# A change to a kernel

A Trainium2 kernel in raw Bass. Each change is traced through the code before it is run; then its result is given, and at the end why.

## The inputs

The reference program's inputs, by name, type and shape:

~~~text
x: float32 [100000, 128]
src: int32 [50000]
dst: int32 [50000]
edge_attr_48: float32 [50000, 48]
edge_weight: float32 [50000]
L0_gnn_W: float32 [512, 128]
L0_gnn_b: float32 [128]
L1_gnn_u: float32 [64, 16]
L1_gnn_W1: float32 [288, 256]
L1_gnn_b1: float32 [256]
L1_gnn_W2: float32 [256, 128]
L1_gnn_b2: float32 [128]
L2_gnn_Wq: float32 [128, 128]
L2_gnn_bq: float32 [128]
L2_gnn_Wk: float32 [128, 128]
L2_gnn_bk: float32 [128]
L2_gnn_Wv: float32 [128, 128]
L2_gnn_bv: float32 [128]
L2_gnn_Wskip: float32 [128, 128]
L2_gnn_bskip: float32 [128]
~~~

## The kernel

This version passes the check below. Parts that the changes do not touch are left out, as marked.

~~~python
from contextlib import ExitStack
import concourse.bass as bass
from concourse import mybir
F32 = mybir.dt.float32
BF16 = mybir.dt.bfloat16
I32 = mybir.dt.int32
I16 = mybir.dt.int16
ALU = mybir.AluOpType
ACT = mybir.ActivationFunctionType
AX = mybir.AxisListType
P = 128
T = 4
G = T * P
SL = 4
# ... lines 15 to 18 left out
FMAX = 3.4028234e38
# ... lines 20 to 25 left out
def gnn_kernel(nc, x_fm, x_rows, src_g, dst_g, dnext_g, src_flat, dst_flat, w_flat, attr_fm,
               W0, b0, u, W1, b1, W2, b2, Wq, bq, Wk, bk, Wv, bv, Ws, bs, out):
    N_PAD = x_rows.shape[0]
    E_PAD = -(-EDGES // (2 * G)) * 2 * G
    EG = E_PAD // G
    NI = -(-NODES // (SL * G))
    EI = -(-EG // SL)
    EC = E_PAD // P
# ... lines 34 to 37 left out
    HID = W1.shape[1]
    HC = HID // P
    UF = u.shape[1]
    N2 = -(-EI // 2)
    N0 = NI - EI - N2
    LF = P
    while E_PAD > P * LF:
        LF *= 2
    LB = LF.bit_length() - 1
    TB = LB + 7
    RP = E_PAD // LF
# ... lines 49 to 55 left out
    with ctx:
# ... lines 57 to 81 left out
        def S(name, s=""):
            key = f"{first_of(name)[0]}{s if by_slot(name) else ''}"
            if key not in sems:
                sems[key] = ctx.enter_context(nc.semaphore(key))
            return sems[key]
# ... lines 87 to 95 left out
        PAIRS = {p: dram("rows_" + "_".join(p), [2, E_PAD]) for p in (
            ("same", "samem"), ("last", "notlast"))}
        ROWS = {n: t[k:k + 1, :] for p, t in PAIRS.items() for k, n in enumerate(p)}
        ROWS["s_same"] = dram("row_s_same", [1, E_PAD])
        ROWS["inv"] = dram("row_inv", [1, E_PAD])
        PAY = dram("PAY", [E_PAD, 4], I32)
        VQ = dram("VQ", [E_PAD, 1], I32)
        SROW = dram("SROW", [1, E_PAD + 2])
        cols_d = dram("cols_d", [3, P])
        bank = [ctx.enter_context(nc.psum_tensor(f"bank{b}", [P, T, P], F32)) for b in range(8)]
        bT1, bTR, bH0, bH1, bMLP, bSK, bIN, bBK = bank
        bH = [bH0, bH1]
        ident = sb("ident", [P, P])
        W0I = sb("W0I", [P, 4, P])
# ... lines 110 to 112 left out
        W1u = sb("W1u", [UF, HID])
        ucol = sb("ucol", [UF, 1])
        b1c = sb("b1c", [P, HC])
        b1u = sb("b1u", [P, HC])
        W2s = sb("W2s", [P, HC, P])
        Wqs, Wks, Wvs = sb("Wqs", [P, P]), sb("Wks", [P, P]), sb("Wvs", [P, P])
        bqc, bkc, bvc = sb("bqc", [P, 1]), sb("bkc", [P, 1]), sb("bvc", [P, 1])
        WsI = sb("WsI", [P, P])
        heads = sb("heads", [P, P])
        drop = sb("drop", [P, P])
        lastrow = sb("lastrow", [1, P])
# ... lines 124 to 127 left out
        wmean = sb("wmean", [P, 4 + HC + 1, 8])
        ones3 = sb("ones3", [3, P], BF16)
        brow = sb("brow", [1, 3, P])
        bres = sb("bres", [1, 3, P])
        bres2 = sb("bres2", [1, 3, P])
        bsp = sb("bsp", [1, 3, 3, P], BF16)
        bias3 = sb("bias3", [3, 3, P], BF16)
        seed_a, seed_c = sb("seed_a", [P, P]), sb("seed_c", [P, P])
        s_q, s_src, s_v, s_out, d_x1, d_out = (sb(n, [P, EC], I32) for n in (
            "s_q", "s_src", "s_v", "s_out", "d_x1", "d_out"))
# ... lines 138 to 152 left out
        sprev, snext = early("sprev", [P, LF]), early("snext", [P, LF])
        sold, ssame, sout, sq_f = (early(n, [P, LF]) for n in ("sold", "ssame", "sout", "sq_f"))
        dstp, dstc, dstn = early("dstp", [P, EC], I32), early("dstc", [P, EC], I32), early("dstn", [P, EC], I32)
        same, samem = early("same", [P, EC]), early("samem", [P, EC])
        notlast, last = early("notlast", [P, EC]), early("last", [P, EC])
        onesE = early("onesE", [P, EC])
        cntl, allsame, inv = early("cntl", [P, EC]), early("allsame", [P, EC]), early("inv", [P, EC])
        crow = early("crow", [1, 3, P])
        ccol = early("ccol", [P, 1])
        gdst, gdn = early("gdst", [P, EC], I32), early("gdn", [P, EC], I32)
        geq = early("geq", [P, EC])
        ctmp = early("ctmp", [P, EC])
        zrow, zrows = early("zrow", [1, P]), early("zrows", [P, P])
        payl = early("payl", [P, LF, 4], I32)
# ... lines 167 to 192 left out
        zE = slots("zE", [P, T, P])
        xT = slots("xT", [P, T, P])
        x1s, x2s, x3s = (slots(n, [P, T, P]) for n in ("x1_", "x2_", "x3_"))
        x1, x2, x3 = ([t[:, :, :] for t in x] for x in (x1s, x2s, x3s))
        x1T = slots("x1T", [P, G])
        hT = [slots(f"hT{c}_", [P, G]) for c in range(HC)]
        t2, x2T, x4 = slots("t2", [P, T, P]), slots("x2T", [P, T, P]), slots("x4", [P, T, P])
# ... lines 200 to 250 left out
        def prepared(eng):
            eng.wait_ge(S("st_rows"), 16 * 6)
            eng.wait_ge(S("st_pay"), 16)
            eng.wait_ge(S("zeroed"), 32)
            eng.wait_ge(S("tables"), 6)
# ... lines 256 to 262 stand in the diff
        assert PB0 <= N0 * SL and len(pay_blocks) - PB0 <= EI * SL
# ... lines 264 to 271 stand in the diff
            def one(i, s):
                zi = i * 2 + s // 2
                if not isinstance(i, int) or zi < EI:
# ... lines 275 to 281 left out
        def steps(eng, n, *stages, unrolled=False, peeled=0):
            def iteration(i):
                for s in range(SL):
                    for stage, lag in stages:
                        back = (s - lag) // SL
                        if not isinstance(i, int) or 0 <= i + back < n:
                            stage(i + back, (s - lag) % SL)
            most = max(lag for _, lag in stages)
            apart = 2 if most else 1
            for i in range(apart):
                iteration(i)
            if unrolled:
                for i in range(apart, n - peeled):
                    iteration(i)
            elif n - peeled > apart:
                with eng.Fori(apart, n - peeled) as i:
                    iteration(i)
            for i in range(max(apart, n - peeled), n + -(-most // SL)):
                iteration(i)
# ... lines 301 to 326 left out
        def _(sp):
# ... lines 328 to 338 left out
            sp.dma_start(dstp[:, :], dst_flat[0:E_PAD].rearrange("(p c) -> p c", p=P)).then_inc(S("ld_prep"), 16)
            sp.dma_start(dstc[:, :], dst_flat[1:E_PAD + 1].rearrange("(p c) -> p c", p=P)).then_inc(S("ld_prep"), 16)
            sp.dma_start(dstn[:, :], dst_flat[2:E_PAD + 2].rearrange("(p c) -> p c", p=P)).then_inc(S("ld_prep"), 16)
            for t, a in ((gdst, dst_g), (gdn, dnext_g)):
                sp.dma_start(t[:, :], a[:, 0:EC]).then_inc(S("ld_prep"), 16)
            for t, a in ((W0I[:, :, :], W0.rearrange("(k p) n -> p k n", p=P)),
# ... lines 345 to 353 left out
                         (brow[:, 0, :], b0.rearrange("(a p) -> a p", a=1)),
                         (brow[:, 1, :], b2.rearrange("(a p) -> a p", a=1)),
                         (brow[:, 2, :], bs.rearrange("(a p) -> a p", a=1))):
                sp.dma_start(t, a).then_inc(S("ld_const"), 16)
            sp.wait_ge(S("init_w1"), 1)
            for t, a in ((W1a[0:AF, :], W1[P:P + AF, :]),
                         (W1a[AM:AK, :], W1[P + AF:P + 2 * AF, :]),
                         (W1m[0:AF, :], W1[P + 2 * AF:P + 3 * AF, :])):
                sp.dma_start(t, a).then_inc(S("ld_const"), 16)
            sp.wait_ge(S("ends"), 1)
            for r in range(2):
                sp.dma_start(SROW[:, r * (E_PAD + 1):r * (E_PAD + 1) + 1], ends[0:1, 0:1]).then_inc(S("st_srow"), 16)
            sp.wait_ge(S("init_zero"), 1)
            for k in range(2):
# ... lines 368 to 383 stand in the diff
            sp.wait_ge(S("carry"), 32)
            sp.dma_start(crow[:, 0:2, :], cols_d[0:2, :].rearrange("(o a) p -> o a p", o=1)).then_inc(S("carry_row"), 16)
            sp.wait_ge(S("carry_scan"), 1)
            sp.dma_start(cols_d[2:3, 1:P], crow[0:1, 2, 0:P - 1]).then_inc(S("carry_out"), 16)
            sp.dma_start(cols_d[2:3, 0:1], zrow[0:1, 0:1]).then_inc(S("carry_out"), 16)
            sp.wait_ge(S("carry_out"), 32)
            sp.dma_start(ccol[:, :], cols_d[2:3, :].rearrange("a p -> p a")).then_inc(S("carry_col"), 16)
# ... lines 391 to 403 stand in the diff
                                                                           ).to_broadcast([P, 2, G])).then_inc(sem, 16)
            def row_load(t, row, g, sem, first=0, n=P):
# ... lines 406 to 408 left out
            def spmm_rows(k):
                def stage(i, s):
# ... lines 411 to 413 left out
                    row_load(fB[s], ROWS["s_same"], i * SL + s, S("ld_row", s))
# ... lines 415 to 422 left out
            def zE_store(k):
                def stage(i, s):
# ... lines 425 to 427 left out
                    sp.dma_start(rows_at(ZE[k], ZR, i * SL + s), zE[s][:, :, :]).then_inc(S("st_z2", s), 16)
# ... lines 429 to 513 left out
            sp.wait_ge(S("placed_v"), 16 * EC)
# ... lines 515 to 525 left out
            def x3_store(i, s):
# ... lines 527 to 529 left out
                sp.dma_start(rows_at(X3, 0, i * SL + s), x3[s]).then_inc(S("st_x3_", s), 16)
# ... lines 531 to 542 left out
        def _(pool):
            pool.memset(ident[:, :], 0.0).then_inc(S("ident0"), 1)
            pool.wait_ge(S("ident0"), 1)
            pool.affine_select(out=ident[:, :], in_=ident[:, :], compare_op=ALU.not_equal, fill=1.0, base=0,
                               pattern=[[-1, P]], channel_multiplier=1).then_inc(S("ident"), 1)
# ... lines 548 to 551 left out
            pool.memset(drop[:, :], 0.0).then_inc(S("drop0"), 1)
            pool.memset(lastrow[:, :], 0.0).then_inc(S("drop0"), 1)
            pool.wait_ge(S("drop0"), 2)
            pool.memset(lastrow[:, P - 1:P], 1.0)
            pool.affine_select(out=drop[:, :], in_=drop[:, :], compare_op=ALU.not_equal, fill=1.0, base=1 - P,
                               pattern=[[0, P]], channel_multiplier=1).then_inc(S("drop1"), 1)
# ... lines 558 to 576 left out
            def scatter(table, rows, index, sem):
                pool.sem_inc(S("go"), 1)
                for t in range(T):
                    pool.indirect_dma_start(
# ... lines 581 to 588 stand in the diff
                for c in pay_blocks[b]:
                    pool.indirect_dma_start(
                        out=pays[:, c, :], out_offset=None, in_=PAY,
                        in_offset=bass.IndirectOffsetOnAxis(ap=s_q[:, c:c + 1], axis=0)).then_inc(S(f"paid{b % 2}"), 16)
            def codes(first, n):
                for c in range(first, min(first + n, EC)):
                    pool.indirect_dma_start(
                        out=VQ, out_offset=bass.IndirectOffsetOnAxis(ap=s_q[:, c:c + 1], axis=0),
                        in_=s_v[:, c:c + 1], in_offset=None,
                        bounds_check=E_PAD - 1, oob_is_err=False).then_inc(S("placed_v"), 16)
            for b in range(PB0):
# ... lines 600 to 612 stand in the diff
                    pay_block(b)
                elif b < len(pay_blocks) + 2:
                    paid(pool, len(pay_blocks), b % 2)
            def z_gather(k):
                def stage(i, s):
                    if void(pool, i, s):
                        return
                    at(pool, "turned", s, seq(k, i))
                    g = i * SL + s
# ... lines 622 to 635 stand in the diff
                if void(pool, i, s):
                    return
# ... lines 638 to 643 stand in the diff
                return (EG - 1 - s) - i * SL if rev else i * SL + s
            def dst_gather(i, s):
                if void(pool, i, s):
                    return
# ... lines 648 to 654 stand in the diff
                first, end = (VR + left * k // EG for k in (g, g + 1))
                codes(first, end - first)
            steps(pool, EI, (dst_gather, 0), (v_scatter, 0), unrolled=True)
# ... lines 658 to 703 left out
        def _(pe):
            pe.wait_ge(S("ident"), 1)
            asked = 0
            def keys_turned(dst, tile, n=P):
                for j in range(LJ):
                    mm = pe.transpose(dst[:, j, 0:n], tile[0:n, j * P:(j + 1) * P], ident[0:n, 0:n])
                mm.then_inc(S("keys_turned"), 1)
            for lv in range(LB + 1, TB + 1):
                for way, dst in enumerate((bT1, bTR)):
                    asked += 1
                    pe.wait_ge(S("keys_sorted"), asked)
# ... lines 715 to 720 stand in the diff
                for k, dst in enumerate(banks):
                    for j in range(LJ):
                        b = (k * LJ + j) * P
                        mm = pe.transpose(dst[:, j, :], tile[:, b:b + P], ident[:, :])
                mm.then_inc(S("keys_turned"), 1)
            sorted_by(asked + 1)
            for a, dst in ((sq_f, bT1), (sold, bTR)):
# ... lines 728 to 731 left out
            keys_turned(bIN, sout, RP)
# ... lines 733 to 735 left out
            for k in range(8):
                mm = pe.transpose((bT1, bTR)[k // 4][0:1, k % 4, :], tot[:, k:k + 1], ident[:, :])
            mm.then_inc(S("keys_turned"), 1)
            sorted_by(asked + 6)
            for k, (row, b) in enumerate(((rowc, 0), (rowc, P), (rowm, 0), (rowm, P), (rown, 1), (rown, P + 1), (rowq, 1),
                                          (rowp, 1))):
                mm = pe.transpose(bH0[:, 0, k:k + 1], row[0:1, b:b + P], ident[0:1, 0:1])
            mm.then_inc(S("keys_turned"), 1)
# ... lines 744 to 746 left out
            pair_turned((bT1, bTR), mkey[0])
            sorted_by(asked + 9)
# ... lines 749 to 770 stand in the diff
                return mm
            def z_turn(k):
# ... lines 773 to 783 left out
            def x_turn(i, s):
# ... lines 785 to 788 left out
                turn(bBK, [xg[s][:, t, :] for t in range(T)]).then_inc(S("x_turned", s), 1)
            def z_back(k):
                def stage(i, s):
# ... lines 792 to 798 left out
                    turn(bBK, [zT[s][:, t * P:(t + 1) * P] for t in range(T)]).then_inc(S("back", s), 1)
                return stage
            def chain_a(kind, i, s):
# ... lines 802 to 811 left out
                for t in range(T):
                    mm = pe.matmul(bT1[:, t, :], xT[s][:, t, :], W0I[:, 0, :], start=False,
                                   stop=kind == "node", skip_group_check=True)
                    if kind == "s":
                        for k in range(3):
                            z = zin[k][s][:, t, :] if k < 2 else zT[s][:, t * P:(t + 1) * P]
                            mm = pe.matmul(bT1[:, t, :], z, W0I[:, k + 1, :], start=False,
                                           stop=k == 2, skip_group_check=True)
                mm.then_inc(S("mm1", s), 1)
            def bias(bank_, k):
# ... lines 822 to 838 left out
            def chain_b2(kind, i, s):
# ... lines 840 to 846 left out
                for h in range(HC):
                    cols = slice(h * P, (h + 1) * P)
                    mm = pe.matmul(bH[h][:, :, :], W1x[:, cols], x1T[s][:, :], start=True, stop=kind != "d")
                    if kind == "d":
                        pe.matmul(bH[h][:, :, :], W1a[0:AK, cols], att[s][0:AK, :], start=False, stop=False)
                        mm = pe.matmul(bH[h][:, :, :], W1m[0:AF, cols], mnt[s][0:AF, :], start=False, stop=True)
                mm.then_inc(S("hidden", s), 1)
            def chain_c(kind, i, s):
# ... lines 855 to 859 left out
                for t in range(T):
                    for h in range(HC):
                        mm = pe.matmul(bMLP[:, t, :], hT[h][s][:, t * P:(t + 1) * P], W2s[:, h, :], start=False,
                                       stop=h == HC - 1, skip_group_check=True)
                mm.then_inc(S("mlp", s), 1)
# ... lines 865 to 893 left out
            def skip(lhs, dst, sem, ones_row=True):
# ... lines 895 to 897 left out
                for t in range(T):
                    mm = pe.matmul(dst[:, t, :], lhs[0:n, t, :], WsI[0:n, :], start=ones_row, stop=True,
                                   skip_group_check=True)
                mm.then_inc(sem, 1)
# ... lines 902 to 931 left out
            for j in range(LJ):
                mm = pe.transpose(bSK[:, j, 0:RP], flat(x4[1])[0:RP, j * P:(j + 1) * P], ident[0:RP, 0:RP])
            mm.then_inc(S("v_turned"), 1)
            pe.wait_ge(S("d_v"), 1)
            all_slots(pe, "x1T", NI + 2 * EI)
            def att_q(i, s):
# ... lines 938 to 941 left out
                pe.matmul(bT1[:, :, :], Wqs[:, :], x2d[s][:, :], start=True, stop=True).then_inc(S("q_mm", s), 1)
# ... lines 943 to 964 left out
            def att_back(i, s):
# ... lines 966 to 970 left out
                for t in range(T):
                    mm = pe.matmul(bH1[:, 0, 2 * t:2 * t + 2], den[s][:, t * P:(t + 1) * P], hsel[:, :],
                                   start=True, stop=True, skip_group_check=True)
                mm.then_inc(S("agg_turned", s), 1)
            steps(pe, EI, (z_turn(4), 0), (att_q, 0), (att_alpha, 1), (att_v, 2), (att_base, 3), (att_k, 0),
# ... lines 976 to 978 left out
            steps(pe, EI, (z_turn(5), 0), (z_back(2), 1), peeled=1)
        @block.scalar
# ... lines 981 to 988 stand in the diff
            act.copy(seed_a[:, :], bT1[:, 0, :])
            act.copy(seed_c[:, :], bMLP[:, 0, :]).then_inc(S("b1u"), 1)
            act.wait_ge(S("b1u"), 2)
            def seed(kind, name, bank_, row, freed, first=0):
                def stage(i, s):
# ... lines 994 to 997 left out
                    act.copy(bank_[:, :, :], row[:, :].rearrange("p (o f) -> p o f", o=1).to_broadcast([P, T, P])
                             ).then_inc(S(name, s), 1)
                return stage
            def seed_mm1(kind, first=0):
                return seed(kind, "seeded_a", bT1, seed_a, "ln1_out", first)
            def seed_mlp(kind, first=0):
                return seed(kind, "seeded_c", bMLP, seed_c, "t2", first)
            def evac(dst, src, sem):
                act.copy(dst, src).then_inc(sem, 1)
# ... lines 1007 to 1016 left out
            def std(kind, k, first=0):
                def stage(i, s):
# ... lines 1019 to 1023 left out
                    last = kind == "node" and k == 2
                    eps = eps4c if last else eps25c if kind == "fin" else epsc
                    act.activation(sd[s][:, :], vr[s][:, :], ACT.Sqrt, bias=eps[:, :], scale=(VAR4 if last else 1.0) / P).then_inc(S(f"deviation{k}", s), 1)
# ... lines 1027 to 1114 left out
            def att_q(i, s):
# ... lines 1116 to 1119 left out
                act.activation(qT[s][:, :], flat(bT1), ACT.Identity, bias=bqc[:, :]).then_inc(S("q_out", s), 1)
# ... lines 1121 to 1145 left out
        def _(dve):
# ... lines 1147 to 1162 left out
            dve.memset(ctmp[:, :], 0.0).then_inc(S("consts"), 1)
# ... lines 1164 to 1219 left out
            for lv in range(1, LB + 1):
                for h in [1 << b for b in range(lv - 1, -1, -1)]:
                    order_step(key[at_key][:, :], h, 2 * h == 1 << lv)
# ... lines 1223 to 1228 stand in the diff
                dve.tensor_scalar(key[0][:, :], key[at_key][:, :], sigs[:, bit:bit + 1], None, ALU.mult
# ... lines 1230 to 1235 stand in the diff
                src = t_bank
                for n, h in enumerate(strides):
                    a = order_step(src, h)
                    if n < len(strides) - 1:
                        dve.drain()
# ... lines 1241 to 1246 stand in the diff
                src = a_bank
                for h in strides:
                    order_step(src, h)
                    dve.drain()
                    src = key[at_key][:, :]
            bit = LIST + 1
# ... lines 1253 to 1258 stand in the diff
            dve.drain()
            def flag_step(src, h):
                g0, g1 = halves(hflag[:, :], h)
                m, d = (t[:, :].rearrange("p (x l) -> p x l", l=h) for t in (swapm, hdiff))
                order_step(src, h, mark=m)
                dve.tensor_tensor(d, g1, g0, ALU.subtract)
# ... lines 1265 to 1268 left out
                return dve.tensor_tensor(g1, g1, d, ALU.subtract)
            src, at_key = t_bank, (LIST + 1) % 2
            for b in range(LIST, -1, -1):
                a = flag_step(src, 1 << b)
                if b:
                    dve.drain()
# ... lines 1275 to 1280 stand in the diff
            dve.drain()
            for b in range(LB - 1, -1, -1):
                flag_step(src, 1 << b)
# ... lines 1284 to 1301 left out
            dve.tensor_scalar(sold[:, :], srcn[:, :], HALF - 0.5, None, ALU.add).then_inc(S("keys_sorted"), 1)
# ... lines 1303 to 1320 left out
            def unmerge_step(n, t, h):
# ... lines 1322 to 1328 left out
                return dve.tensor_tensor(hi, hi, d, ALU.subtract)
            def pair_copy(dst, banks):
                for k, b in enumerate(banks):
# ... lines 1332 to 1336 left out
            dve.tensor_tensor(notlq[:, :], dstA[:, :], dstnA[:, :], ALU.is_equal)
# ... lines 1338 to 1340 left out
            dve.tensor_scalar(mkey[0][:, LF:2 * LF], sold[:, :], 2.0, 1.0, ALU.mult, ALU.add)
            dve.drain()
            merge_step(0, LF).then_inc(S("keys_sorted"), 1)
            dve.scalar_tensor_tensor(out=lq[:, :], in0=notlq[:, :], scalar=float(1 << 20), in1=pos[:, :],
# ... lines 1345 to 1350 stand in the diff
            turned(rounds + 3)
            pair_copy(mkey[0], (bH0, bH1))
            at_m = 0
# ... lines 1354 to 1356 left out
            dve.wait_ge(S("ld_srow"), 32)
            dve.wait_ge(S("scan_consts"), 1)
            dve.tensor_tensor(ssame[0:RP, :], sold[0:RP, :], sprev[0:RP, :], ALU.is_equal).then_inc(S("s_rows"), 1)
            dve.tensor_tensor(srcn[:, :], sold[:, :], snext[:, :], ALU.is_equal)
            dve.drain()
            dve.scalar_tensor_tensor(out=sout[0:RP, :], in0=srcn[0:RP, :], scalar=float(BIG), in1=sold[0:RP, :],
# ... lines 1363 to 1368 stand in the diff
            for n in range(LB):
                merge_step(8 + n, 1 << LB - 1 - n)
                dve.drain()
# ... lines 1372 to 1383 left out
            dve.tensor_tensor(key_d[:, :], merged[:, :], key_d[:, :], ALU.subtract)
# ... lines 1385 to 1394 left out
            for best, flags in ((qlast, lq), (plast, lp)):
                dve.tensor_tensor_scan(best[:, ::-1], low2[:, 0:LF][:, ::-1], flags[:, ::-1], TOP, ALU.max, ALU.min)
# ... lines 1397 to 1403 left out
            dve.tensor_copy(tot[:, 7:8], plast[:, 0:1]).then_inc(S("keys_sorted"), 1)
            dve.memset(rowc[:, 0:1], 0.0)
            dve.memset(rowm[:, 0:1], -8.0)
# ... lines 1407 to 1412 stand in the diff
            dve.drain()
            n = 2 * P
            dve.tensor_tensor_scan(rowc[:, 1:n + 1], ones2[0:1, 0:n], totr[:, 0:n], 0.0, ALU.mult, ALU.add)
# ... lines 1416 to 1420 left out
            dve.tensor_tensor_scan(rowp[:, 0:P][:, ::-1], low2[0:1, 0:P], totr[:, 3 * n + P:4 * n][:, ::-1], TOP,
                                   ALU.max, ALU.min).then_inc(S("keys_sorted"), 1)
            turned(rounds + 7)
            dve.tensor_copy(car[:, :], bH0[:, 0, 0:8])
            dve.drain()
            for k in range(2):
                w = slice(k * LF, (k + 1) * LF)
# ... lines 1428 to 1450 left out
            a.then_inc(S("keys_sorted"), 1)
# ... lines 1452 to 1457 left out
            a.then_inc(S("keys_sorted"), 1)
# ... lines 1459 to 1475 left out
            dve.tensor_copy(payl[:, :, 0], dstA[:, :]).then_inc(S("payload"), 1)
            dve.drain()
            dve.tensor_tensor(zcode[:, :], lq[:, :], zcode[:, :], ALU.subtract)
            dve.drain()
            dve.tensor_copy(payl[:, :, 1].bitcast(F32), wA[:, :]).then_inc(S("payload"), 1)
            dve.tensor_tensor(payl[:, :, 2], zcode[:, :], y0, ALU.add).then_inc(S("payload"), 1)
            dve.tensor_copy(payl[:, :, 3], qlast[:, :]).then_inc(S("payload"), 1)
            dve.drain()
            dve.tensor_tensor(x1i[:, :], x1i[:, :], dA[:, :], ALU.add)
            dve.tensor_tensor(vA[:, :], vA[:, :], plast[:, :], ALU.add).then_inc(S("keys_sorted"), 1)
            dve.tensor_copy(table(s_out), turned_rows(bIN)).then_inc(S("tables"), 1)
# ... lines 1487 to 1560 stand in the diff
                def stage(i, s):
                    c = li(kind, k, i + first)
# ... lines 1563 to 1709 left out
            def att_max(i, s):
# ... lines 1711 to 1723 left out
                dve.tensor_tensor(elt[s], flat(bSK), mbuf[s][:, 1:G + 1], ALU.subtract).then_inc(S("centred", s), 1)
                ready(dve, "decayed", s, i)
                dve.tensor_tensor(dlt[s], dlt[s], mbuf[s][:, 1:G + 1], ALU.subtract).then_inc(S("delta", s), 1)
# ... lines 1727 to 1743 left out
            def att_out(i, s):
# ... lines 1745 to 1759 left out
                dve.tensor_tensor(t2[s][:, :, :], bBK[:, :, :], aggn[s][:, :, :], ALU.add).then_inc(S("t3", s), 1)
# ... lines 1761 to 1785 left out
            dve.tensor_copy(flat(x4[1])[0:RP, 0:LF], flat(x4[0])[0:RP, 0:LF].bitcast(I32)).then_inc(S("v_f"), 1)
            dve.wait_ge(S("v_turned"), 1)
            dve.tensor_copy(d_v[:, :].rearrange("p (a j) -> p j a", j=LJ), bSK[:, 0:LJ, 0:RP]).then_inc(S("d_v"), 1)
# ... lines 1789 to 1820 left out
def kernel(**inputs):
# ... lines 1822 to 1828 left out
    E_PAD = -(-E // (SL * G)) * SL * G
    if N_PAD != 2 * E_PAD:
        N_PAD = max(N_PAD, 2 * E_PAD)
        E_PAD = N_PAD // 2
# ... lines 1833 to 1866 left out
~~~

## The check

Each version is built for the chip and then run in the instruction-level simulator with its race detector on. The run must end, and the outputs must be finite and agree with the reference within bounds. A version can fail by a data race, a semaphore race, a deadlock, NaN or inf, wrong values, a read of memory that it has not written, or a refusal by the build. The simulator fills memory that was never written with NaN and refuses most reads of bytes that still belong to an earlier tile.

## Change 1, to the kernel above

~~~diff
--- before.py
+++ after.py
@@ -256,7 +256,7 @@
         PIECES, RUN = 28, 8
         assert N_X % (RUN * PIECES) == 0
         PAY0, PAY1 = 5, 2
-        V0, V1, V2 = 3, 0, 0
+        VG1, VG2, VG3 = 40, 36, 44
         pay_blocks = [range(c, min(c + PAY0, EC)) for c in range(0, min(EC, N0 * SL * PAY0), PAY0)]
         PB0 = len(pay_blocks)
         pay_blocks += [range(c, min(c + PAY1, EC)) for c in range(N0 * SL * PAY0, EC, PAY1)]
@@ -264,8 +264,6 @@
         for g in range(EG):
             landed = PB0 * PAY0 + PAY1 * (g - 1) if g < len(pay_blocks) - PB0 + 2 else EC
             assert T * g + T <= max(landed, PB0 * PAY0)
-        VA = (PB0 - 1) * V0
-        VB = min(len(pay_blocks) - PB0, EI * SL) * V1 + max(EI * SL - (len(pay_blocks) - PB0), 0) * V2
         def paid(eng, n, parity):
             eng.wait_ge(S(f"paid{parity}"), 16 * sum(len(b) for b in pay_blocks[parity:n:2]))
         def half(stage, e):
@@ -368,16 +366,6 @@
                 sp.dma_start(ZE[k][0:ZR, :].rearrange("(p r) f -> p r f", p=P),
                              zrows[:, :].rearrange("p (o f) -> p o f", o=1).to_broadcast([P, ZR // P, P])
                              ).then_inc(S("zeroed"), 16)
-            sp.wait_ge(S("keys_sorted"), 2 * (TB - LB) + 1)
-            sp.dma_start(SROW[:, 1:E_PAD + 1].rearrange("a (p f) -> (a p) f", f=LF), sold[0:RP, :]
-                         ).then_inc(S("st_srow"), 16)
-            sp.wait_ge(S("st_srow"), 48)
-            for t, o in ((sprev, 0), (snext, 2)):
-                sp.dma_start(t[0:RP, :], SROW[:, o:o + E_PAD].rearrange("a (p f) -> (a p) f", f=LF)
-                             ).then_inc(S("ld_srow"), 16)
-            sp.wait_ge(S("payload"), 4)
-            sp.dma_start(PAY.rearrange("(p f) w -> p (f w)", f=LF),
-                         payl[0:RP, :, :].rearrange("p f w -> p (f w)")).then_inc(S("st_pay"), 16)
             sp.wait_ge(S("cnt_local"), 2)
             sp.dma_start(cols_d[0:1, :].rearrange("a p -> p a"), cntl[:, EC - 1:EC]).then_inc(S("carry"), 16)
             sp.dma_start(cols_d[1:2, :].rearrange("a p -> p a"), allsame[:, EC - 1:EC]).then_inc(S("carry"), 16)
@@ -391,13 +379,23 @@
             sp.wait_ge(S("flags"), 1)
             for nm, t in (("same", same), ("samem", samem), ("notlast", notlast), ("last", last)):
                 sp.dma_start(ROWS[nm].rearrange("a (p c) -> (a p) c", p=P), t[:, :]).then_inc(S("st_rows"), 16)
-            sp.wait_ge(S("inv"), 1)
+            sp.wait_ge(S("keys_sorted"), 2 * (TB - LB) + 1)
+            sp.dma_start(SROW[:, 1:E_PAD + 1].rearrange("a (p f) -> (a p) f", f=LF), sold[0:RP, :]
+                         ).then_inc(S("st_srow"), 16)
+            sp.wait_ge(S("st_srow"), 48)
+            for t, o in ((sprev, 0), (snext, 2)):
+                sp.dma_start(t[0:RP, :], SROW[:, o:o + E_PAD].rearrange("a (p f) -> (a p) f", f=LF)
+                             ).then_inc(S("ld_srow"), 16)
+            sp.wait_ge(S("s_rows"), 1)
+            sp.dma_start(ROWS["s_same"].rearrange("a (p f) -> (a p) f", f=LF), ssame[0:RP, :]).then_inc(S("st_rows"), 16)
+            sp.wait_ge(S("inv"), 2)
             sp.dma_start(ROWS["inv"].rearrange("a (p c) -> (a p) c", p=P), inv[:, :]).then_inc(S("st_rows"), 16)
             sp.wait_ge(S("bias_split"), 3)
             for k in range(3):
                 sp.dma_start(bias3[k:k + 1, :, :], bsp[0:1, k, :, :]).then_inc(S("ld_bias"), 16)
-            sp.wait_ge(S("s_rows"), 1)
-            sp.dma_start(ROWS["s_same"].rearrange("a (p f) -> (a p) f", f=LF), ssame[0:RP, :]).then_inc(S("st_rows"), 16)
+            sp.wait_ge(S("payload"), 4)
+            sp.dma_start(PAY.rearrange("(p f) w -> p (f w)", f=LF),
+                         payl[0:RP, :, :].rearrange("p f w -> p (f w)")).then_inc(S("st_pay"), 16)
             prepared(sp)
             def pair_load(t, pair, g, sem):
                 sp.dma_start(t[:, :, :], PAIRS[pair][:, epos(g)].rearrange("(o k) n -> o k n", o=1
@@ -581,8 +579,9 @@
                         out=table, out_offset=bass.IndirectOffsetOnAxis(ap=index[t], axis=0),
                         in_=rows[t], in_offset=None,
                         bounds_check=table.shape[0] - 1, oob_is_err=False).then_inc(sem, 16)
-            pool.wait_ge(S("tables"), 1)
-            pool.wait_ge(S("st_pay"), 16)
+            prepared(pool)
+            for s in range(SL):
+                pool.memset(x2T[s][:, :, :], 1.0).then_inc(S("ones_rows"), 1)
             def pay_block(b):
                 if b >= 2:
                     paid(pool, b - 1, b % 2)
@@ -600,13 +599,8 @@
                 if b >= 2:
                     ready(pool, "mm1", (b - 2) % SL, (b - 2) // SL)
                 pay_block(b)
-                if b == 1:
-                    pool.wait_ge(S("tables"), 5)
-                if b >= 1:
-                    codes((b - 1) * V0, V0)
             for parity in range(2):
                 paid(pool, PB0, parity)
-            prepared(pool)
             def pay_more(i, s):
                 b = PB0 + i * SL + s
                 if b < len(pay_blocks):
@@ -622,14 +616,13 @@
                     index = pay_cols(2 if k else 0, g)
                     gather([x_rows, ZE[0], ZE[1]][k], P, gat[s], index, S("gathered", s))
                 return stage
-            def codes_more(i, s):
-                g = i * SL + s
-                codes(VA + sum(V1 if b < len(pay_blocks) - PB0 else V2 for b in range(g)),
-                      V1 if g < len(pay_blocks) - PB0 else V2)
-            steps(pool, EI, (pay_more, 0), (z_gather(0), 0), (codes_more, 0), unrolled=True)
+            steps(pool, EI, (pay_more, 0), (z_gather(0), 0), unrolled=True)
+            pool.wait_ge(S("tables"), 5)
+            codes(0, VG1)
             all_slots(pool, "st_z2", EI * 16)
             pool.wait_ge(S("zeroed"), 32)
             steps(pool, N2, (two(z_gather(1)), 0), unrolled=True)
+            codes(VG1, VG2)
             all_slots(pool, "st_z2", 2 * EI * 16)
             all_slots(pool, "st_x4", 16 * NI)
             def x_gather(i, s):
@@ -638,6 +631,7 @@
                 reuse(pool, "x_turned", s, i)
                 gather(x_rows, P, xg[s], cols(s_src, i * SL + s), S("gathered_x", s))
             steps(pool, EI, (z_gather(2), 0), (x_gather, 0), unrolled=True)
+            codes(VG1 + VG2, VG3)
             all_slots(pool, "st_x1_", (NI + EI) * 16)
             all_slots(pool, "turned", 3 * EI)
             def edge_group(i, s, rev):
@@ -648,7 +642,7 @@
                 at(pool, "x1_turned", s, ci("d", i))
                 at(pool, "t2", s, ci("d", i))
                 gather(X1, P, gat[s], cols(d_x1, edge_group(i, s, True)), S("gathered", s))
-            VR = VA + VB
+            VR = VG1 + VG2 + VG3
             def v_scatter(i, s):
                 g = i * SL + s
                 left = max(EC - VR, 0)
@@ -715,6 +709,17 @@
                     keys_turned(dst, key[0])
                     if lv == TB and way:
                         keys_turned(bH0, hflag)
+                    if lv == TB - 1 and way:
+                        pe.wait_ge(S("W_ready"), 8)
+                        pe.wait_ge(S("b_rows"), 3)
+                        pe.matmul(bBK[:, 0, :], drop[:, :], WsI[:, :], start=True, stop=False, skip_group_check=True)
+                        pe.matmul(bBK[:, 0, :], lastrow[:, :], brow[:, 2, :], start=False, stop=True,
+                                  skip_group_check=True)
+                        pe.wait_ge(S("ld_const"), 16 * 19)
+                        for c in range(HC):
+                            mm = pe.matmul(bBK[:, 1, c:c + 1], W1u[:, c * P:(c + 1) * P], ucol[:, :],
+                                           start=True, stop=True, skip_group_check=True)
+                        mm.then_inc(S("u_part"), 1)
             def sorted_by(n):
                 pe.wait_ge(S("keys_sorted"), n)
             def pair_turned(banks, tile):
@@ -749,22 +754,15 @@
             keys_turned(bH0, x1i, RP)
             keys_turned(bH1, vA, RP)
             pe.wait_ge(S("tables"), 6)
-            pe.wait_ge(S("W_ready"), 6 + HC)
-            pe.matmul(bBK[:, 0, :], drop[:, :], WsI[:, :], start=True, stop=False, skip_group_check=True)
-            pe.matmul(bBK[:, 0, :], lastrow[:, :], brow[:, 2, :], start=False, stop=True, skip_group_check=True
-                      ).then_inc(S("Ws_mm"), 1)
-            pe.wait_ge(S("ld_const"), 16 * 19)
-            for c in range(HC):
-                mm = pe.matmul(bT1[:, c, 0:1], W1u[:, c * P:(c + 1) * P], ucol[:, :], start=True, stop=True)
-            mm.then_inc(S("u_part"), 1)
             pe.wait_ge(S("b1u"), 1)
-            pe.wait_ge(S("W_ready"), 7 + HC)
+            pe.wait_ge(S("W_ready"), 9)
             pe.wait_ge(S("ld_bias"), 48)
             pe.wait_ge(S("consts"), 1)
             for k, dst in enumerate((bT1, bMLP)):
                 mm = pe.matmul(dst[:, :, :], ones3[:, :], bias3[:, k:k + 1, :].to_broadcast([3, T, P]),
                                start=True, stop=True, skip_group_check=True)
             mm.then_inc(S("u_part"), 1)
+            pe.wait_ge(S("ones_rows"), SL)
             def turn(dst, tiles):
                 for t in range(T):
                     mm = pe.transpose(dst[:, t, :], tiles[t], ident[:, :])
@@ -981,8 +979,9 @@
         def _(act):
             act.wait_ge(S("u_part"), 1)
             for c in range(HC):
-                a = act.activation(b1u[:, c:c + 1], bT1[:, c, 0:1], ACT.Identity, bias=b1c[:, c:c + 1])
+                a = act.activation(b1u[:, c:c + 1], bBK[:, 1, c:c + 1], ACT.Identity, bias=b1c[:, c:c + 1])
             a.then_inc(S("b1u"), 1)
+            act.copy(WsI[:, :], bBK[:, 0, :]).then_inc(S("W_ready"), 1)
             act.wait_ge(S("b1u"), 1)
             act.wait_ge(S("consts"), 1)
             act.wait_ge(S("u_part"), 2)
@@ -1223,6 +1222,74 @@
                     dve.drain()
             def turned(n):
                 dve.wait_ge(S("keys_turned"), n)
+            centred_w = [W0I[:, k, :] for k in range(4)] + [W2s[:, c, :] for c in range(HC)] + [WsI[:, :]]
+            wide = [slice(0, EC // 2), slice(EC // 2, EC)]
+            def flags_beside(n):
+                if n == 1:
+                    dve.wait_ge(S("ld_prep"), 80)
+                    dve.tensor_tensor(same[:, :], dstc[:, :], dstp[:, :], ALU.is_equal).then_inc(S("prep"), 1)
+                    dve.tensor_tensor(notlast[:, :], dstc[:, :], dstn[:, :], ALU.is_equal)
+                elif n == 2:
+                    dve.tensor_tensor(last[:, :], dstc[:, :], dstn[:, :], ALU.not_equal)
+                    dve.wait_ge(S("prep"), 1)
+                    dve.tensor_scalar(samem[:, :], same[:, :], 0.5, FMAX, ALU.subtract, ALU.mult
+                                      ).then_inc(S("prep"), 1)
+                elif n == 3:
+                    dve.tensor_tensor_scan(cntl[:, :], same[:, :], onesE[:, :], 0.0, ALU.mult, ALU.add
+                                           ).then_inc(S("cnt_local"), 1)
+                elif n == 4:
+                    dve.tensor_tensor_scan(allsame[:, :], same[:, :], ctmp[:, :], 1.0, ALU.mult, ALU.add
+                                           ).then_inc(S("cnt_local"), 1)
+                elif n == 5:
+                    dve.wait_ge(S("prep"), 2)
+                    dve.tensor_scalar(samem[:, :], samem[:, :], 2.0, None, ALU.mult).then_inc(S("flags"), 1)
+                    dve.tensor_tensor(geq[:, :], gdst[:, :], gdn[:, :], ALU.is_equal)
+                elif n == 6:
+                    dve.wait_ge(S("ld_const"), 16 * 19)
+                    dve.wait_ge(S("ident"), 1)
+                    dve.wait_ge(S("drop1"), 1)
+                    dve.tensor_tensor(W0I[:, 0, :], W0I[:, 0, :], ident[:, :], ALU.add)
+                    dve.tensor_tensor(WsI[:, :], WsI[:, :], ident[:, :], ALU.add)
+                    dve.tensor_tensor(drop[:, :], ident[:, :], drop[:, :], ALU.subtract).then_inc(S("W_ready"), 1)
+                elif n == 7:
+                    for k, w in enumerate(centred_w):
+                        dve.bn_stats(wmean[:, k, 0:6], w)
+                elif n == 8:
+                    for k in range(len(centred_w)):
+                        dve.bn_aggr(wmean[:, k, 6:8], wmean[:, k, 0:6])
+                elif n == 9:
+                    for k, w in enumerate(centred_w):
+                        dve.tensor_scalar(w, w, wmean[:, k, 6:7], None, ALU.subtract).then_inc(S("W_ready"), 1)
+                elif n == 10:
+                    for k in range(3):
+                        dve.bn_stats(wmean[0:1, k, 0:6], brow[:, k, :])
+                    dve.wait_ge(S("carry_row"), 16)
+                    dve.tensor_tensor_scan(crow[:, 2, :], crow[:, 1, :], crow[:, 0, :], 0.0, ALU.mult, ALU.add
+                                           ).then_inc(S("carry_scan"), 1)
+                elif n == 11:
+                    for k in range(3):
+                        dve.bn_aggr(wmean[0:1, k, 6:8], wmean[0:1, k, 0:6])
+                elif n == 12:
+                    for k in range(3):
+                        dve.tensor_scalar(brow[:, k, :], brow[:, k, :], wmean[0:1, k, 6:7], None, ALU.subtract
+                                          ).then_inc(S("b_rows"), 1)
+            def bias_split(n):
+                if n == 1:
+                    dve.tensor_copy(bsp[:, 0, :, :], brow[:, :, :]).then_inc(S("bias_split"), 1)
+                elif n == 2:
+                    dve.wait_ge(S("bias_split"), 1)
+                    dve.tensor_tensor(bres[:, :, :], brow[:, :, :], bsp[:, 0, :, :], ALU.subtract
+                                      ).then_inc(S("prep"), 1)
+                elif n == 3:
+                    dve.wait_ge(S("prep"), 3)
+                    dve.tensor_copy(bsp[:, 1, :, :], bres[:, :, :]).then_inc(S("bias_split"), 1)
+                elif n == 4:
+                    dve.wait_ge(S("bias_split"), 2)
+                    dve.tensor_tensor(bres2[:, :, :], bres[:, :, :], bsp[:, 1, :, :], ALU.subtract
+                                      ).then_inc(S("prep"), 1)
+                elif n == 5:
+                    dve.wait_ge(S("prep"), 4)
+                    dve.tensor_copy(bsp[:, 2, :, :], bres2[:, :, :]).then_inc(S("bias_split"), 1)
             rounds = 0
             for lv in range(LB + 1, TB):
                 bit = lv - LB
@@ -1230,6 +1297,7 @@
                                   ).then_inc(S("keys_sorted"), 1)
                 at_key = 0
                 rounds += 1
+                flags_beside(rounds)
                 turned(rounds)
                 strides = [1 << b for b in range(bit - 1, -1, -1)]
                 at_key = len(strides) % 2
@@ -1241,6 +1309,7 @@
                     src = key[at_key][:, :]
                 a.then_inc(S("keys_sorted"), 1)
                 rounds += 1
+                flags_beside(rounds)
                 turned(rounds)
                 strides = [1 << b for b in range(LB - 1, -1, -1)]
                 at_key = 0
@@ -1253,6 +1322,8 @@
             dve.tensor_scalar(key[0][:, :], key[at_key][:, :], sigs[:, bit:bit + 1], None, ALU.mult
                               ).then_inc(S("keys_sorted"), 1)
             rounds += 1
+            dve.wait_ge(S("b_rows"), 3)
+            bias_split(1)
             turned(rounds)
             dve.tensor_copy(hflag[:, :].rearrange("p (j a) -> p j a", a=P),
                             sides[:, :].rearrange("p (o a) -> p o a", o=1).to_broadcast([P, LJ, P]))
@@ -1275,6 +1346,10 @@
                 src = key[at_key][:, :]
             a.then_inc(S("keys_sorted"), 1)
             rounds += 2
+            bias_split(2)
+            dve.wait_ge(S("carry_col"), 16)
+            dve.scalar_tensor_tensor(out=ctmp[:, :], in0=allsame[:, :], scalar=ccol[:, 0:1], in1=cntl[:, :],
+                                     op0=ALU.mult, op1=ALU.add).then_inc(S("counted"), 1)
             turned(rounds)
             src, at_key = a_bank, 0
             dve.tensor_copy(hflag[:, :], h_bank)
@@ -1345,6 +1420,7 @@
                                      op0=ALU.mult, op1=ALU.add)
             dve.tensor_scalar(npos[:, 0:LF], pos[:, :], 1.0 - NS, None, ALU.add)
             dve.tensor_scalar(npos[:, LF:2 * LF], pos[:, :], 1.0, None, ALU.add)
+            bias_split(3)
             turned(rounds + 2)
             dve.tensor_copy(table(s_q), turned_rows(bT1)).then_inc(S("tables"), 1)
             dve.tensor_copy(table(s_src), turned_rows(bTR)).then_inc(S("tables"), 1)
@@ -1363,6 +1439,9 @@
                                      op0=ALU.mult, op1=ALU.add).then_inc(S("keys_sorted"), 1)
             dve.scalar_tensor_tensor(out=lp[:, :], in0=srcn[:, :], scalar=float(1 << 20), in1=pos[:, :],
                                      op0=ALU.mult, op1=ALU.add).then_inc(S("keys_sorted"), 1)
+            dve.wait_ge(S("counted"), 1)
+            dve.reciprocal(inv[:, wide[0]], ctmp[:, wide[0]]).then_inc(S("inv"), 1)
+            bias_split(4)
             turned(rounds + 5)
             at_m = 1 - LB % 2
             pair_copy(mkey[at_m], (bMLP, bSK))
@@ -1407,6 +1486,8 @@
             dve.memset(rown[:, 2 * P:2 * P + 1], TOP)
             dve.memset(rowq[:, P:P + 1], TOP)
             dve.memset(rowp[:, P:P + 1], TOP)
+            dve.reciprocal(inv[:, wide[1]], ctmp[:, wide[1]]).then_inc(S("inv"), 1)
+            bias_split(5)
             turned(rounds + 6)
             for k, b in enumerate((bT1, bTR)):
                 dve.tensor_copy(totr[:, k * T * P:(k + 1) * T * P], flat(b)[0:1, :])
@@ -1487,74 +1568,9 @@
             turned(rounds + 11)
             dve.tensor_copy(table(d_x1), turned_rows(bH0)).then_inc(S("tables"), 1)
             dve.tensor_copy(table(s_v), turned_rows(bH1)).then_inc(S("tables"), 1)
-            dve.wait_ge(S("ld_prep"), 80)
-            dve.tensor_tensor(same[:, :], dstc[:, :], dstp[:, :], ALU.is_equal).then_inc(S("prep"), 1)
-            dve.tensor_tensor(notlast[:, :], dstc[:, :], dstn[:, :], ALU.is_equal)
-            dve.tensor_tensor(last[:, :], dstc[:, :], dstn[:, :], ALU.not_equal)
-            dve.tensor_tensor(geq[:, :], gdst[:, :], gdn[:, :], ALU.is_equal)
-            dve.drain()
-            dve.tensor_scalar(samem[:, :], same[:, :], 0.5, FMAX, ALU.subtract, ALU.mult).then_inc(S("prep"), 1)
-            dve.wait_ge(S("prep"), 2)
-            dve.tensor_scalar(samem[:, :], samem[:, :], 2.0, None, ALU.mult).then_inc(S("flags"), 1)
             dve.scalar_tensor_tensor(out=d_out[:, :], in0=geq[:, :], scalar=float(BIG), in1=d_x1[:, :],
                                      op0=ALU.mult, op1=ALU.add).then_inc(S("tables"), 1)
-            dve.tensor_tensor_scan(cntl[:, :], same[:, :], onesE[:, :], 0.0, ALU.mult, ALU.add
-                                   ).then_inc(S("cnt_local"), 1)
-            dve.drain()
-            dve.memset(ctmp[:, :], 0.0)
-            dve.drain()
-            dve.tensor_tensor_scan(allsame[:, :], same[:, :], ctmp[:, :], 1.0, ALU.mult, ALU.add
-                                   ).then_inc(S("cnt_local"), 1)
-            dve.wait_ge(S("carry_row"), 16)
-            dve.tensor_tensor_scan(crow[:, 2, :], crow[:, 1, :], crow[:, 0, :], 0.0, ALU.mult, ALU.add
-                                   ).then_inc(S("carry_scan"), 1)
-            dve.wait_ge(S("carry_col"), 16)
-            dve.scalar_tensor_tensor(out=ctmp[:, :], in0=allsame[:, :], scalar=ccol[:, 0:1], in1=cntl[:, :],
-                                     op0=ALU.mult, op1=ALU.add).then_inc(S("prep"), 1)
-            dve.wait_ge(S("prep"), 3)
-            dve.reciprocal(inv[:, :], ctmp[:, :]).then_inc(S("inv"), 1)
-            dve.wait_ge(S("ld_const"), 16 * 19)
-            dve.wait_ge(S("ident"), 1)
-            dve.tensor_tensor(W0I[:, 0, :], W0I[:, 0, :], ident[:, :], ALU.add)
-            dve.tensor_tensor(WsI[:, :], WsI[:, :], ident[:, :], ALU.add)
-            dve.drain()
-            centred_w = [W0I[:, k, :] for k in range(4)] + [W2s[:, c, :] for c in range(HC)] + [WsI[:, :]]
-            for k, w in enumerate(centred_w):
-                dve.bn_stats(wmean[:, k, 0:6], w)
-            dve.drain()
-            for k in range(len(centred_w)):
-                dve.bn_aggr(wmean[:, k, 6:8], wmean[:, k, 0:6])
-            dve.drain()
-            for k, w in enumerate(centred_w):
-                dve.tensor_scalar(w, w, wmean[:, k, 6:7], None, ALU.subtract).then_inc(S("W_ready"), 1)
-            for k in range(3):
-                dve.bn_stats(wmean[0:1, k, 0:6], brow[:, k, :])
-            dve.drain()
-            for k in range(3):
-                dve.bn_aggr(wmean[0:1, k, 6:8], wmean[0:1, k, 0:6])
-            dve.drain()
-            for k in range(3):
-                dve.tensor_scalar(brow[:, k, :], brow[:, k, :], wmean[0:1, k, 6:7], None, ALU.subtract)
-            dve.drain()
-            dve.wait_ge(S("drop1"), 1)
-            dve.tensor_tensor(drop[:, :], ident[:, :], drop[:, :], ALU.subtract).then_inc(S("W_ready"), 1)
-            dve.wait_ge(S("Ws_mm"), 1)
-            dve.tensor_copy(WsI[:, :], bBK[:, 0, :]).then_inc(S("W_ready"), 1)
-            left = brow
-            for k in range(3):
-                dve.tensor_copy(bsp[:, k, :, :], left[:, :, :]).then_inc(S("bias_split"), 1)
-                if k < 2:
-                    dve.wait_ge(S("bias_split"), k + 1)
-                    nxt = [bres, bres2][k]
-                    dve.tensor_tensor(nxt[:, :, :], left[:, :, :], bsp[:, k, :, :], ALU.subtract
-                                      ).then_inc(S("prep"), 1)
-                    dve.wait_ge(S("prep"), k + 4)
-                    left = nxt
             prepared(dve)
-            for s in range(SL):
-                dve.memset(zE[s][:, :, :], 0.0)
-                dve.memset(x2T[s][:, :, :], 1.0)
-                dve.memset(x3[s], 0.0)
             dve.memset(zT[SL - 1][:, :], 0.0).then_inc(S("carry0"), 1)
             dve.wait_ge(S("carry0"), 1)
             def power(kind, k, first=0):
~~~

### Trace

1. Hunks in order.
- Constants: V0/V1/V2 become VG1=40, VG2=36, VG3=44; VA and VB go.
- sp: the SROW, sprev/snext and PAY transfers move behind the carry and flag transfers; the `inv` wait becomes 2.
- pool: starts with `prepared(pool)` and memsets x2T to 1.0 (`ones_rows`); `codes` runs in three chunks; VR is their sum.
- PE: Ws and u matmuls move into level TB-1, into bBK[:,0,:] and bBK[:,1,c]; waits W_ready 8, b_rows 3, later W_ready 9, ones_rows.
- act: reads bBK[:,1], copies bBK[:,0] to WsI.
- DVE: `flags_beside` and `bias_split` are spread through the sort; `counted`, `b_rows` and a split `inv` are new; the old block goes, with its zE, x2T and x3 memsets.

2. Code chunks. Chunks cover columns 0..39, 40..75 and 76..119, each clipped by `min(first + n, EC)`. `VR` = 120 and `left = max(EC - VR, 0)`, so v_scatter covers the remainder as g runs to EG. Each column increments placed_v once, total 16*EC, as sp expects. The chunks read s_v, written by tables increment 5; `pool.wait_ge(S("tables"), 5)` and already `prepared` cover it.

3. Does the round count reach 12? TB = LB+7, so lv takes LB+1..LB+6: six levels, two rounds each, n=1..12. Every branch runs once. keys_sorted is then 12, 13, 14, and `sold` makes 15 = 2*7+1, which is sp's wait.

4. Can sp and DVE block each other? cnt_local reaches 2 at n=3 and n=4. sp then sends cols_d and loads crow; DVE waits carry_row at n=10 and raises carry_scan. sp sends ccol; DVE waits carry_col after round 14. sp's flags wait was met at n=5. Only then does sp wait for keys_sorted 15, which DVE reaches after carry_col. ld_srow, s_rows, inv 2, bias_split 3 and payload 4 follow in the same order on both queues. No cycle in the printed lines.

5. W_ready: with HC=2 (bH has two banks), centred_w has 4+2+1 = 7 entries; drop at n=6 adds 1, making 8. PE waits for 8 and b_rows 3 after its turn of round 12. DVE issues n=12 before `turned(12)`, so b_rows does not depend on that wait. ACT's ninth increment follows u_part 1, which follows PE's wait for 8, so it cannot supply the 8. PE's `W_ready` 9 then requires both.

6. bBK: column block 0 is finished (`stop=True`) before block 1 starts. The later start clears written-bits over the bank, not data, as the Trainium skill's PSUM page says, so block 0's sum survives. Two u columns at 0 and 1 each complete in one matmul. ACT reads after u_part 1, which sits on the last matmul; TensorE matmuls complete in program order. The next printed bBK writes, x_turn and z_back, come after W_ready 9. Some sort transposes are left out; the printed ones use other banks.

7. Same-engine dependencies inside flags_beside. same (n=1) to samem (n=2): with bit=1 there is one stride, and `dve.wait_ge(S("prep"), 1)` closes it. n=3 follows the second loop, which drains each stride. n=4 reads ctmp, whose zero memset carries `consts` at the start, long before. n=5 waits prep 2. W0I from n=6 to bn_stats n=7, stats n=7 to aggr n=8 (bit=4, four drains), aggr to subtract n=9: drains lie between each. brow 10, 11, 12 likewise. brow to bsp: wait b_rows 3. bres, bsp, bres2 use prep 3, 4 and bias_split 1, 2; the counts match, since ctmp moved to `counted`.

8. inv: `counted` 1 is waited before the first half; both halves raise inv, and sp waits for 2. Closed.

9. x2T: pool writes after `prepared(pool)`, so the last reads of early tiles (st_rows, st_pay, zeroed, tables 6) are behind it. PE waits ones_rows SL before its first turn, so a writer fed by those turns comes later. The old DVE ordering has a replacement.

10. zE and x3 memsets have no replacement. Whether anything reads them before a full write depends on left-out lines; zE_store and x3_store read whole tiles, but their producers are not printed. This stays open with some risk of NaN.

11. The tail after `turned(rounds + 11)`. Three DVE instructions are now consecutive:
`tensor_copy(table(d_x1), turned_rows(bH0))` writes d_x1 with tables 4,
`tensor_copy(table(s_v), ...)` raises tables 5,
`scalar_tensor_tensor(out=d_out, in0=geq, ..., in1=d_x1)` reads d_x1.
Does anything order the read after the first write? In the old text a `dve.drain()` and a prep wait lay between them. Both were in the removed block. No wait on tables 4 or 5 and no drain is left on DVE there. turned(rounds+11) precedes the write, so it cannot serve.

12. Is queue order enough? The VectorE page says the automatic pipeline flush does not make a same-engine read-after-write safe. It does also report that one intervening DVE op removed the stale read in its measurements, and s_v's copy is such an op, so values on silicon might be right. That is an observation, not a completion wait in the program. A detector that demands ordering has none here: s_v's copy does not consume d_x1 or wait on its semaphore. geq, written at n=5, is separated by many drains and is fine.

13. Step 12 compared with neighbours: srcn to sout, zcode to payl and carry0 all have an explicit drain or self-wait, consistent with a dependency needing one but not proof of it. The finding rests on the missing edge in step 11.

14. Weighing: the deadlock, count and bank questions close. The unordered d_x1 write and read occurs on every run, during setup, ahead of any use of zE or x3. Forecast: the race detector should report d_x1 between the DVE copy and the DVE d_out computation. The remaining doubts are whether one intervening instruction is accepted as ordering, and the unseen zE/x3 producers.

Verdict before the run: it fails with a data race (chance of passing: 22 in 100).

### Result

The version failed with a data race.

~~~text
RaceCondition: Single-core race (core 0)
READ(d_x1) without proper synchronization with prior op WRITE(d_x1) which is DVE instruction #703, but this READ is only synchronized with DVE instructions through #701.
Prior Instruction I-27255 : DVE TensorCopy wait:S[keys_turned]>=26 out=[dt.int32@d_x1_set:[[392, 128], [1, 4], [4, 98]]] in=[dt.float32@bank2_set:[[512, 128], [128, 4], [1, 98]]]  update:S[tables]++1
Current Instruction I-27257 : DVE TensorScalarPtr out=[dt.int32@d_out_set:[[392, 128], [1, 392]]] in=[dt.float32@geq_set:[[392, 128], [1, 392]], 8388608, dt.int32@d_x1_set:[[392, 128], [1, 392]]] op0=AluOpType.mult reverse0=False op1=AluOpType.add reverse1=False apply_transpose=False is_tensor_scalar_addr=False is_scalar_tensor_tensor=True is_tensor_tensor_scan=False negate_second_output=False  update:S[tables]++1
~~~

## Trying a fix

Step 11 found this fault: instruction I-27255, DVE #703, is the `d_x1` copy, and I-27257 is the `d_out` computation that reads it, synchronized only through #701. A `dve.drain()` after the `s_v` copy supplies the missing completion; the other moved dependencies have waits or drains.

~~~diff
--- before.py
+++ after.py
@@ -1569,4 +1569,5 @@
             dve.tensor_copy(table(d_x1), turned_rows(bH0)).then_inc(S("tables"), 1)
             dve.tensor_copy(table(s_v), turned_rows(bH1)).then_inc(S("tables"), 1)
+            dve.drain()
             dve.scalar_tensor_tensor(out=d_out[:, :], in0=geq[:, :], scalar=float(BIG), in1=d_x1[:, :],
                                      op0=ALU.mult, op1=ALU.add).then_inc(S("tables"), 1)
~~~

The drain completes both table copies before `d_out` reads `d_x1`, and `geq` was already ordered. It changes no semaphore count, takes no space and waits only on earlier DVE work, so it adds no deadlock. The main risk is a second fault behind the first: the removed memsets of `zE` and `x3` may leave bytes unwritten, and their producers are not printed. The printed moved lines otherwise appear ordered, so passing is likely. Chance of passing: 77 in 100.

The patched version passed the check.

The run confirms that one `dve.drain()` before the `d_out` computation removes the report and that nothing else fails in the check; the patched version was not run on a chip. The patch cures the fault and keeps the whole change. A self-wait on `tables` 4, placed after the `s_v` copy, would be narrower, but no run tested it.

## Why change 1 failed

The rule comes from the message: the checker wants a DVE read ordered after the completion of an earlier DVE write, and queue order does not count. Before the change, one `dve.drain()` and the wait for `prep` 2 in the deleted block stood between this write and this read. Moving the flag work up the queue took them away.

The Trainium skill's VectorE page says the pipeline flush does not make a same-engine read-after-write safe. It also reports that one intervening DVE op removed the stale read in its measurements, and the `s_v` copy is such an op. That measurement is not a completion signal in the program, and the version was not run on a chip, so harm there is unclear.

The trace in hindsight. Step 11 decided it and holds. Recounted: 12 rounds in the level loop, `keys_sorted` 15, `W_ready` 8 then 9, `prep` 4, and `tables` 4, 5, 6 for `d_x1`, `s_v`, `d_out`.

Step 12's doubt, whether one intervening instruction counts as ordering, is settled for the checker: it does not. Step 10's doubt about the dropped `zE` and `x3` memsets rested on left-out producers. The patched version drops them too and passes, so they are no fault in the simulator. Steps 4 and 6 also leaned partly on lines left out, and the patched version shows no failure there.

To carry over. When a block is moved away from between a DVE write and a DVE read of the same tile, check whether the drains and self-waits that left with it were the only ordering of that pair; an unrelated DVE copy in between did not satisfy the checker.
